# A change to a kernel

A Trainium2 kernel in Tile. Each change is traced through the code before it is run; then its result is given, and at the end why.

## The inputs

The reference program's inputs, by name, type and shape:

~~~text
x: float32 [4, 1024, 256]
ctx_1024: float32 [4, 77, 256]
_lenS2: int32 [4]
L0_attn_ln_w: float32 [256]
L0_attn_ln_b: float32 [256]
L0_attn_Wq: float32 [256, 256]
L0_attn_Wk: float32 [256, 256]
L0_attn_Wv: float32 [256, 512]
L0_attn_conv_q: float32 [256, 4]
L0_attn_conv_k: float32 [256, 4]
L0_attn_conv_v: float32 [512, 4]
L0_attn_Wb: float32 [256, 4]
L0_attn_Wa: float32 [256, 4]
L0_attn_A_log: float32 [4]
L0_attn_dt_bias: float32 [4]
L0_attn_Wg: float32 [256, 512]
L0_attn_norm_w: float32 [128]
L0_attn_Wo: float32 [512, 256]
L0_xattn_Wq: float32 [256, 1024]
L0_xattn_Wk: float32 [256, 1024]
L0_xattn_Wv: float32 [256, 1024]
L0_xattn_Wo: float32 [1024, 256]
L0_xattn_q_norm_w: float32 [64]
L0_xattn_k_norm_w: float32 [64]
L0_ffn_router_w: float32 [8, 256]
L0_ffn_gate_w: float32 [8, 256, 512]
L0_ffn_gate_b: float32 [8, 512]
L0_ffn_up_w: float32 [8, 256, 512]
L0_ffn_up_b: float32 [8, 512]
L0_ffn_down_w: float32 [8, 512, 256]
L0_ffn_down_b: float32 [8, 256]
~~~

## The kernel

This version passes the check below. Parts that the changes do not touch are left out, as marked.

~~~python
from contextlib import ExitStack
from itertools import chain
import numpy as np
import concourse.bass as bass
import concourse.tile as tile
from concourse import mybir
from concourse._compat import with_exitstack
F32 = mybir.dt.float32
I32 = mybir.dt.int32
AF = mybir.ActivationFunctionType
ALU = mybir.AluOpType
AX = mybir.AxisListType
PSUM = bass.MemoryType.PSUM
P = 128
B, T, D = 4, 1024, 256
NS = T // P
KC = D // P
H, HK, HV = 4, 64, 128
DV = H * HV
NCH = (2 * D + DV) // P
NQK = 2 * D // P
KCONV = 4
HALO = KCONV - 1
XH, XD, SC = 16, 64, 77
XC = XH * XD // P
NE, FF = 8, 512
FC = FF // P
EPS = 1e-5
Q = 32
NQ = P // Q
NT = (2 * B * T + NE * (P - 1)) // P
STRIDE = B * T + P
NROW = NE * STRIDE + NE * P
EW = 2 * KC * FF + FC * D
B_G, B_U, B_D = 0, NE * FF, 2 * NE * FF
C_LNW, C_LNB = 0, KC
C_CONV = 2 * KC
C_XQ = C_CONV + NCH * KCONV
C_XK = C_XQ + 1
C_GB = C_XK + 1
C_UB = C_GB + NE * FC
NCOLS = C_UB + NE * FC
R_ALOG, R_DT, R_NW = 0, H, 2 * H
NROWS = 2 * H + HV
K_ID, K_LE, K_GT, K_NGE, K_ONE = range(5)
NSQ = 5
N_POS, N_PART, N_HEAD = 0, SC, SC + 1
N_LT = N_HEAD + 2
N_FREE = N_LT + NE * NE
N_STEP = N_FREE + NE
N_UNIT = N_STEP + max(NT, B * T // P)
NNARROW = N_UNIT + Q * Q // 2
# ... lines 53 to 74 left out
def kernel_body(ctx: ExitStack, tc: tile.TileContext, a: dict, out: bass.AP):
    nc = tc.nc
    mm = nc.tensor.matmul
    def bc(ap, shape):
        return ap.to_broadcast(shape)
    const = ctx.enter_context(tc.tile_pool(name="const", bufs=1))
    ps_pool = ctx.enter_context(tc.tile_pool(name="ps", bufs=8, space=PSUM))
    def bank(name):
        return ps_pool.tile([P, 512], F32, tag="bank", name=name)
    sq = const.tile([P, NSQ, P], F32, name="sq")
    nc.sync.dma_start(out=sq, in_=a["consts"])
    nw = const.tile([P, N_UNIT], F32, name="nw")
    nc.sync.dma_start(out=nw, in_=a["narrow"][:, 0:N_UNIT])
    cols = const.tile([P, NCOLS], F32, name="cols")
    nc.sync.dma_start(out=cols, in_=a["cols"])
    rows = const.tile([P, NROWS], F32, name="rows")
    nc.sync.dma_start(out=rows, in_=a["rows"])
    ident, le, gt, nge, ones = (sq[:, n, :] for n in (K_ID, K_LE, K_GT, K_NGE, K_ONE))
    rw = const.tile([P, KC, NE], F32, name="rw")
    nc.scalar.dma_start(out=rw, in_=a["rwT"].rearrange("(c p) e -> p c e", p=P))
    nhalf = const.tile([P, XH], F32, name="nhalf")
    nc.gpsimd.memset(nhalf, -0.5)
    phalf = const.tile([P, B], F32, name="phalf")
# ... lines 98 to 100 left out
    bd = tc.dram_tile([2 * NE * FC, P], F32, name="bd")
    pbr = bank("pbr")
    nc.tensor.transpose(pbr[0 : 2 * NE * FC, 0:P], cols[:, C_GB:NCOLS], ident)
    br = const.tile([2 * NE * FC, P], F32, name="br")
    nc.vector.tensor_copy(br, pbr[0 : 2 * NE * FC, 0:P])
    nc.sync.dma_start(out=bd, in_=br)
    zero = const.tile([P, 1, D], F32, name="zero")
# ... lines 108 to 113 left out
    xd = tc.dram_tile([NS * B * P, D], F32, name="xd")
    def tokens(i, src=None):
        if src is None:
            return xd[i * B * P : (i + 1) * B * P, :].rearrange("(b p) d -> p b d", b=B)
        return src[:, i * P : (i + 1) * P, :].rearrange("b p d -> p b d")
    def rsqrt(pool, src, n, eps, scale, name):
        r = pool.tile([P, n], F32, tag=name, name=name, bufs=4)
        nc.vector.tensor_scalar(r, src, scale, eps, ALU.mult, ALU.add)
        nc.gpsimd.tensor_tensor(r, r, nhalf[:, :n], ALU.pow)
        return r
    def layernorm(pool, dst, src, name):
        st = pool.tile([P, 6], F32, tag=f"st{name}", name=f"st{name}", bufs=4)
        mv = pool.tile([P, 2], F32, tag=f"mv{name}", name=f"mv{name}", bufs=4)
        nc.vector.bn_stats(st, src)
        nc.vector.bn_aggr(mv, st)
        r = rsqrt(pool, mv[:, 1:2], 1, EPS, 1.0, f"rs{name}")
        nc.vector.tensor_scalar(dst, src, mv[:, 0:1], r, ALU.subtract, ALU.mult)
    def interleave(*gens):
        gens = list(gens)
        while gens:
            for g in list(gens):
                if next(g, gens) is gens:
                    gens.remove(g)
    scan_scope, proj_scope = ExitStack(), ExitStack()
    wp = scan_scope.enter_context(tc.tile_pool(name="dw", bufs=1))
    wk = scan_scope.enter_context(tc.tile_pool(name="dwk", bufs=2))
    slab = scan_scope.enter_context(tc.tile_pool(name="dslab", bufs=3))
    pj = proj_scope.enter_context(tc.tile_pool(name="pj", bufs=1, side="right"))
    wqkv = pj.tile([P, KC, NCH * P], F32, name="wqkv")
    wba = pj.tile([P, KC, 2 * H], F32, name="wba")
    off = 0
# ... lines 145 to 150 left out
    wg = wp.tile([P, KC, DV], F32, name="wg")
    nc.scalar.dma_start(out=wg, in_=a["L0_attn_Wg"].rearrange("(c p) n -> p c n", p=P))
    wo = wp.tile([P, H, D], F32, name="wo")
# ... lines 154 to 156 left out
    nwc = wp.tile([P, 1], F32, name="nwc")
# ... lines 158 to 161 left out
    nega = pj.tile([P, H], F32, name="nega")
# ... lines 163 to 165 left out
    for b in range(B):
        s = wp.tile([P, 2, 2 * HV], F32, tag=f"state{b}", name=f"state{b}")
        nc.gpsimd.memset(s, 0.0)
        state.append(s)
    before = []
# ... lines 171 to 191 left out
    def project(i, made):
        made["x"] = xi = slab.tile([P, B, D], F32, tag="xi", name="xi", bufs=3)
        nc.sync.dma_start(out=xi, in_=tokens(i, a["x"]))
        nT = slab.tile([P, KC, B, HALO + P], F32, tag="nT", name="nT")
# ... lines 196 to 201 left out
        for b in range(B):
            n = pj.tile([P, D], F32, tag="nrm", name="nrm", bufs=4)
# ... lines 204 to 232 left out
        def small(name):
            return slab.tile([P, B, H], F32, tag=name, name=name)
# ... lines 235 to 245 left out
        nc.scalar.activation(u, u, AF.Exp, scale=-1.0)
# ... lines 247 to 268 left out
        ex = slab.tile([P, 3, B, H], F32, tag="ex", name="ex")
        nc.scalar.activation(ex.rearrange("p n b h -> p (n b h)"), pd[:, 0 : 3 * B * H], AF.Exp)
        el = slab.tile([P, B, 2], F32, tag="el", name="el")
# ... lines 272 to 275 left out
        qw = slab.tile([P, B, 2, H], F32, tag="qw", name="qw")
        nc.vector.tensor_copy(qw[:, :, 0, :], ex[:, 0])
        nc.vector.tensor_scalar_mul(qw[:, :, 1, :], ex[:, 0], -1.0)
        kq = [slab.tile([P, 2, B, P], F32, tag=f"kq{r}", name="kq", bufs=3) for r in range(2)]
        pss = bank("pss")
        for r in range(2):
            for n in range(2):
                yield from convolve(kq[r][:, n], (1 - n) * 2 + r, nT)
                sqr = wk.tile([P, B, P], F32, tag="sqr", name="sqr", bufs=3)
# ... lines 285 to 305 left out
    def values(made):
        made["v"] = v = [slab.tile([P, B, P], F32, tag=f"v{c}", name="v", bufs=2) for c in range(H)]
        for c in range(H):
            yield from convolve(v[c], NQK + c, made["nT"])
    def work(name, shape, **kw):
        return wk.tile(shape, F32, tag=name, name=name, **kw)
# ... lines 312 to 319 left out
        mm(pe, lhsT=gt, rhs=ee[:, :, 1, :], start=True, stop=True)
# ... lines 321 to 348 left out
    def blocks(i, made):
        n = NQ * B * H
        mine = slice((i % 2) * n, (i % 2 + 1) * n)
        def diagonal(x, j):
            return x[j * Q : (j + 1) * Q, :, j * Q : (j + 1) * Q]
        def kept(x, j):
            r0 = (i % 2) * n + j * B * H
            return x[r0 : r0 + B * H, :].rearrange("h (s t) -> s h t", s=Q)
        for j in range(NQ):
            nc.sync.dma_start(out=kept(ab, j), in_=diagonal(made["bp"][:, 0], j))
        am = slab.tile([P, Q, Q], F32, tag="am", name="am", bufs=1)
        for half in range(2):
# ... lines 361 to 363 left out
        ut = slab.tile([P, Q // 2, Q], F32, tag="ut", name="ut", bufs=1)
        pr = slab.tile([P, Q // 2, Q], F32, tag="pr", name="pr", bufs=1)
# ... lines 366 to 377 left out
        for half in range(2):
# ... lines 379 to 437 left out
    def scan(i, b, made):
        tt, bp = made["tt"][:, b * H : (b + 1) * H], made["bp"][:, 1, b * H : (b + 1) * H]
        nT, kq = made["nT"], made["kq"]
        pt = bank("ptok")
# ... lines 442 to 488 left out
        py = bank("py")
# ... lines 490 to 546 left out
        so = slab.tile([P, H], F32, tag="so", name="so", bufs=4)
# ... lines 548 to 552 left out
        for kc in range(KC):
# ... lines 554 to 572 left out
        px = bank("px")
# ... lines 574 to 582 left out
    for j in range(2):
        tt = wp.tile([P, B * H, P], F32, tag=f"tt{j}", name=f"tt{j}")
        nc.gpsimd.memset(tt, 0.0)
        tts.append(tt)
    def prepared(i):
        made[i]["bp"] = slab.tile([P, 2, B * H, P], F32, tag="bp", name="bp", bufs=2)
        made[i]["tt"] = tts[i % 2]
        gens = [prepare(i, b, made[i]) for b in range(B)]
        interleave(*(chain(*gens[n::2]) for n in range(2)))
        blocks(i, made[i])
    def inverted(i):
        gens = [invert(b, made[i]) for b in range(B)]
        interleave(*(chain(*gens[n::2]) for n in range(2)))
    def scans(i):
        return [
            chain(scan(i, b, made[i]), scan(i, b + 1, made[i])) for b in range(0, B, 2)
        ]
    interleave(project(0, made[0]))
    prepared(0)
    interleave(values(made[0]), project(1, made[1]))
    inverted(0)
    for i in range(NS - 1):
        prepared(i + 1)
        ahead = [project(i + 2, made[i + 2])] if i + 2 < NS else []
        interleave(*scans(i), chain(values(made[i + 1]), *ahead))
        inverted(i + 1)
    proj_scope.close()
    xw_scope, xkv_scope = ExitStack(), ExitStack()
    xkv = xkv_scope.enter_context(tc.tile_pool(name="xkv", bufs=1, side="right"))
    xwk = xkv.tile([P, KC, XH * XD], F32, name="xwk")
    xwv = xkv.tile([P, KC, XH * XD], F32, name="xwv")
    def xload(w, n):
        nc.sync.dma_start(out=w, in_=a[f"L0_xattn_{n}"].rearrange("(c p) n -> p c n", p=P))
    xload(xwk, "Wk")
    xload(xwv, "Wv")
    interleave(*scans(NS - 1))
    scan_scope.close()
    keep = ctx.enter_context(tc.tile_pool(name="keep", bufs=1))
    xw = xw_scope.enter_context(tc.tile_pool(name="xw", bufs=1))
    xwq = xw.tile([P, KC, XH * XD], F32, name="xwq")
    xwo = xw.tile([P, XC, D], F32, name="xwo")
    xload(xwq, "Wq")
    xload(xwo, "Wo")
    xs = []
    for i in range(NS):
        xt = keep.tile([P, B, D], F32, tag=f"xs{i}", name=f"xs{i}")
        nc.sync.dma_start(out=xt, in_=tokens(i))
        xs.append(xt)
    x_scope = ExitStack()
    xk = x_scope.enter_context(tc.tile_pool(name="xk", bufs=1))
    xp = x_scope.enter_context(tc.tile_pool(name="xp", bufs=2))
    kbd = xk.tile([P, XC, B, 2 * SC], F32, name="kbd")
    nc.gpsimd.memset(kbd, 0.0)
    vs = xk.tile([SC, B, XH * XD], F32, name="vs")
    ctx_scope = ExitStack()
    cp = ctx_scope.enter_context(tc.tile_pool(name="cp", bufs=2))
    cx = cp.tile([SC, B, D], F32, name="cx", bufs=1)
    nc.sync.dma_start(out=cx, in_=a["ctx_1024"].rearrange("b s d -> s b d"))
    leni = cp.tile([P, B], I32, name="leni", bufs=1)
    nc.sync.dma_start(out=leni, in_=a["lens"])
    lens = xk.tile([P, B], F32, name="lens")
    nc.vector.tensor_copy(lens, leni)
    alive = xk.tile([SC, B], F32, name="alive")
    nc.vector.tensor_scalar(alive, lens[:SC], nw[:SC, N_PART : N_PART + 1], None, ALU.is_gt)
    bias = xk.tile([P, B, SC], F32, name="bias")
    for b in range(B):
        nc.vector.tensor_scalar(
            bias[:, b, :], nw[:, N_POS : N_POS + SC], lens[:, b : b + 1], -1e9, ALU.is_ge, ALU.mult
        )
    wqk = xk.tile([P, 1], F32, name="wqk")
    nc.vector.tensor_tensor(wqk, cols[:, C_XQ : C_XQ + 1], cols[:, C_XK : C_XK + 1], ALU.mult)
    cT = cp.tile([P, KC, B * SC], F32, name="cT", bufs=1)
    for c in range(KC):
        pt = bank("pc")
        for b in range(B):
            nc.tensor.transpose(
# ... lines 659 to 661 left out
    def context(b):
        def projected(w, j):
            ps = bank("pkv")
            for kc in range(KC):
                mm(
                    ps[:SC, :],
                    lhsT=cT[:, kc, b * SC : (b + 1) * SC],
                    rhs=w[:, kc, j * 512 : (j + 1) * 512],
                    start=kc == 0,
                    stop=kc == KC - 1,
                )
            return ps[:SC, :]
        for j in range(2):
            pv = projected(xwv, j)
            yield
            nc.scalar.copy(vs[:, b, j * 512 : (j + 1) * 512], pv)
        for j in range(2):
            pk = projected(xwk, j)
            yield
            pk3 = pk.rearrange("p (h d) -> p h d", d=XD)
            ksq = cp.tile([SC, XH // 2, XD], F32, tag="ksq", name="ksq")
            nc.scalar.activation(ksq, pk3, AF.Square)
            ks = cp.tile([SC, XH // 2], F32, tag="ks", name="ks")
            nc.vector.tensor_reduce(ks, ksq, AX.X, ALU.add)
            kr = cp.tile([SC, XH // 2], F32, tag="kr", name="kr")
            nc.vector.tensor_scalar(kr, ks, 1.0 / XD, EPS, ALU.mult, ALU.add)
            nc.gpsimd.tensor_tensor(kr, kr, nhalf[:SC, : XH // 2], ALU.pow)
            nc.gpsimd.tensor_scalar_mul(kr, kr, alive[:, b : b + 1])
            kn = cp.tile([SC, XH // 2, XD], F32, tag="kn", name="kn", bufs=4)
            nc.vector.tensor_tensor(kn, pk3, bc(kr.unsqueeze(2), [SC, XH // 2, XD]), ALU.mult)
            yield
            pt = bank("pkt")
            for c in range(4):
                nc.tensor.transpose(
                    pt[:, c * SC : (c + 1) * SC],
                    kn[:, 2 * c : 2 * c + 2, :].rearrange("p h d -> p (h d)"),
                    ident[:SC, :SC],
                )
            yield
            for q in range(2):
                r = slice(q * XD, (q + 1) * XD)
                nc.vector.tensor_scalar_mul(
                    kbd[r, 4 * j : 4 * j + 4, b, q * SC : (q + 1) * SC],
                    pt[r, 0 : 4 * SC].rearrange("p (c s) -> p c s", s=SC),
                    wqk[r],
                )
    interleave(*(context(b) for b in range(B)))
    ctx_scope.close()
    xkv_scope.close()
    xq = x_scope.enter_context(tc.tile_pool(name="xq", bufs=2))
    def queries(i, t):
        xT = xp.tile([P, KC, B * P], F32, tag="xT", name="xT", bufs=1)
        for c in range(KC):
            pt = bank("pxt")
            for b in range(B):
                nc.tensor.transpose(
                    pt[:, b * P : (b + 1) * P], xs[i][:, b, c * P : (c + 1) * P], ident
                )
            yield
            nc.scalar.copy(xT[:, c, :], pt)
        t["qT"] = qT = xq.tile([P, XC, B * P], F32, tag="qT", name="qT")
        pss = bank("pss")
        for c in range(XC):
            pp = bank("pq")
            for kc in range(KC):
                mm(
                    pp,
                    lhsT=xwq[:, kc, c * P : (c + 1) * P],
                    rhs=xT[:, kc, :],
                    start=kc == 0,
                    stop=kc == KC - 1,
                )
            yield
            nc.scalar.copy(qT[:, c, :], pp)
            qsq = xp.tile([P, B * P], F32, tag="qsq", name="qsq")
            nc.scalar.activation(qsq, pp, AF.Square)
            yield
            for b in range(B):
                mm(
                    pss[:, b * XH + 2 * c : b * XH + 2 * c + 2],
                    lhsT=qsq[:, b * P : (b + 1) * P],
                    rhs=nw[:, N_HEAD : N_HEAD + 2],
                    start=True,
                    stop=True,
                )
        ss = xp.tile([P, B, XH], F32, tag="qss", name="qss")
        nc.vector.tensor_copy(ss.rearrange("p b h -> p (b h)"), pss[:, 0 : B * XH])
        t["ss"] = ss
    def attend(i, b, t):
        rq = rsqrt(xp, t["ss"][:, b, :], XH, XD * EPS, 1.0, "rq")
        sc = xq.tile([P, XH, SC], F32, tag="sc", name="sc", bufs=4)
        for c0, n in ((0, 3), (3, 3), (6, 2)):
            ps = bank("psc")
            for c in range(c0, c0 + n):
                mm(
                    ps[:, (c - c0) * 2 * SC : (c - c0 + 1) * 2 * SC],
                    lhsT=t["qT"][:, c, b * P : (b + 1) * P],
                    rhs=kbd[:, c, b, :],
                    start=True,
                    stop=True,
                )
            yield
            nc.vector.tensor_tensor(
                sc[:, 2 * c0 : 2 * (c0 + n), :],
                ps[:, 0 : n * 2 * SC].rearrange("p (h s) -> p h s", s=SC),
                bc(rq[:, 2 * c0 : 2 * (c0 + n)].unsqueeze(2), [P, 2 * n, SC]),
                ALU.mult,
            )
        nc.gpsimd.tensor_tensor(sc, sc, bc(bias[:, b : b + 1, :], [P, XH, SC]), ALU.add)
        yield
        top = xp.tile([P, XH], F32, tag="top", name="top", bufs=4)
        nc.vector.tensor_reduce(top, sc, AX.X, ALU.max)
        nc.vector.tensor_tensor(sc, sc, bc(top.unsqueeze(2), [P, XH, SC]), ALU.subtract)
        nc.scalar.activation(sc, sc, AF.Exp)
        yield
        den = xp.tile([P, XH], F32, tag="den", name="den", bufs=4)
        nc.vector.tensor_reduce(den, sc, AX.X, ALU.add)
        nc.vector.reciprocal(den, den)
        nc.gpsimd.tensor_tensor(sc, sc, bc(den.unsqueeze(2), [P, XH, SC]), ALU.mult)
        yield
        oT = xp.tile([P, XC, P], F32, tag="oT", name="oT", bufs=4)
        for g in range(4):
            pt = bank("pat")
            for h in range(4):
                nc.tensor.transpose(pt[:SC, h * P : (h + 1) * P], sc[:, 4 * g + h, :], ident)
            yield
            aT = xp.tile([SC, 4, P], F32, tag="aT", name="aT", bufs=3)
            if g % 2:
                nc.scalar.copy(aT.rearrange("p h t -> p (h t)"), pt[:SC, :])
            else:
                nc.vector.tensor_copy(aT.rearrange("p h t -> p (h t)"), pt[:SC, :])
            po = bank("pav")
            for h in range(4):
                r = slice((h % 2) * XD, (h % 2 + 1) * XD)
                mm(
                    po[r, (h // 2) * P : (h // 2 + 1) * P],
                    lhsT=vs[:, b, (4 * g + h) * XD : (4 * g + h + 1) * XD],
                    rhs=aT[:, h, :],
                    start=True,
                    stop=True,
                )
            yield
            nc.scalar.copy(oT[:, 2 * g : 2 * g + 2, :].rearrange("p c t -> p (c t)"), po[:, 0 : 2 * P])
        px = bank("pxo")
        for c in range(XC):
            mm(px[:, 0:D], lhsT=oT[:, c, :], rhs=xwo[:, c, :], start=c == 0, stop=c == XC - 1)
        yield
        x2 = xp.tile([P, D], F32, tag="x2", name="x2")
        nc.vector.tensor_tensor(x2, xs[i][:, b, :], px[:, 0:D], ALU.add)
        layernorm(xp, xs[i][:, b, :], x2, "c")
    t = [{} for _ in range(NS)]
    interleave(queries(0, t[0]))
    for i in range(NS):
        ahead = [queries(i + 1, t[i + 1])] if i + 1 < NS else []
        interleave(*ahead, *(attend(i, b, t[i]) for b in range(B)))
    x_scope.close()
    xw_scope.close()
    ek = ctx.enter_context(tc.tile_pool(name="ek", bufs=1))
    r_scope = ExitStack()
    rp = r_scope.enter_context(tc.tile_pool(name="rp", bufs=1, side="right"))
    wall = ek.tile([P, NE * EW], F32, name="wall")
    for e in range(NE):
        for off, n, w in ((0, "gate_w", FF), (KC * FF, "up_w", FF), (2 * KC * FF, "down_w", D)):
            k = KC if w == FF else FC
            nc.sync.dma_start(
                out=wall[:, e * EW + off : e * EW + off + k * w].rearrange("p (c n) -> p c n", n=w),
                in_=a[f"L0_ffn_{n}"][e].rearrange("(c p) n -> p c n", p=P),
            )
    ball = ek.tile([P, B_D + NE * D], F32, name="ball")
    nc.scalar.dma_start(out=ball[:, 0:B_D].rearrange("p (n c) -> p n c", c=P), in_=bc(bd.rearrange("(o n) c -> o n c", o=1), [P, 2 * NE * FC, P]))
    nc.scalar.dma_start(out=ball[:, B_D:], in_=bc(a["L0_ffn_down_b"].rearrange("(o e) d -> o (e d)", o=1), [P, NE * D]))
    def tiles():
        def t(name, shape, dt=F32):
            return rp.tile(shape, dt, name=name)
        full = t("full", [P, NE, T * B // P])
        nt, upto = t("nt", [P, NE]), t("upto", [P, NE])
        steps = nw[:, N_STEP : N_STEP + T * B // P].unsqueeze(1)
        count = t("count", [P, NE])
        nc.vector.tensor_tensor(count, free, nw[:, N_FREE : N_FREE + NE], ALU.subtract)
        nc.vector.tensor_tensor(
            full, bc(count.unsqueeze(2), [P, NE, T * B // P]), bc(steps, [P, NE, T * B // P]), ALU.is_gt
        )
        nc.vector.tensor_reduce(nt, full, AX.X, ALU.add)
        sq8 = t("sq8", [P, NE, NE])
        lt = nw[:, N_LT : N_LT + NE * NE].rearrange("p (e j) -> p e j", e=NE)
        nc.vector.tensor_tensor(sq8, bc(nt.unsqueeze(1), [P, NE, NE]), lt, ALU.mult)
        nc.vector.tensor_reduce(upto, sq8, AX.X, ALU.add)
        nc.vector.tensor_tensor(upto, upto, nt, ALU.add)
        past = t("past", [P, NT, NE])
        number = bc(nw[:, N_STEP : N_STEP + NT].unsqueeze(2), [P, NT, NE])
        nc.vector.scalar_tensor_tensor(
            past, number, 1.0 / P, bc(upto.unsqueeze(1), [P, NT, NE]), ALU.mult, ALU.is_ge
        )
        ex_, row = t("tex", [P, NT]), t("trow", [P, NT])
        nc.vector.tensor_reduce(ex_, past, AX.X, ALU.add)
        nc.vector.tensor_tensor(past, past, bc(nt.unsqueeze(1), [P, NT, NE]), ALU.mult)
        nc.vector.tensor_reduce(row, past, AX.X, ALU.add)
        nc.vector.scalar_tensor_tensor(
            row, row, -1.0 * P, nw[:, N_STEP : N_STEP + NT], ALU.mult, ALU.add
        )
        nc.vector.scalar_tensor_tensor(row, ex_, 1.0 * STRIDE, row, ALU.mult, ALU.add)
        nc.vector.tensor_scalar_min(ex_, ex_, NE - 1.0)
        ei, ri = (ek.tile([P, NT], I32, name=n) for n in ("ei", "ri"))
        nc.vector.tensor_copy(ei, ex_)
        nc.vector.tensor_copy(ri, row)
        n = NS * B * 2
        flat = at.rearrange("p i b k -> p (i b k)")
        gap = t("gap", [P, n, NE])
        behind = nw[:, N_FREE : N_FREE + NE]
        nc.vector.tensor_scalar(nt, nt, 1.0 * P, -1.0 * STRIDE, ALU.mult, ALU.add)
        nc.vector.scalar_tensor_tensor(
            gap, bc(flat.unsqueeze(2), [P, n, NE]), -1.0 * STRIDE, bc(behind.unsqueeze(1), [P, n, NE]), ALU.add, ALU.is_gt
        )
        nc.vector.tensor_tensor(gap, gap, bc(nt.unsqueeze(1), [P, n, NE]), ALU.mult)
        moved = t("moved", [P, n])
        nc.vector.tensor_reduce(moved, gap, AX.X, ALU.add)
        nc.vector.tensor_tensor(flat, flat, moved, ALU.add)
        nc.vector.tensor_copy(found, at)
        return ei, ri
    slots, found = (ek.tile([P, NS, B, 2], I32, name=n) for n in ("slots", "found"))
    at = ek.tile([P, NS, B, 2], F32, name="at")
    share = ek.tile([P, NS, B, 2], F32, name="share")
    free = ek.tile([P, NE], F32, name="free")
    nc.vector.tensor_copy(free, nw[:, N_FREE : N_FREE + NE])
    def route(i):
        xT = rp.tile([P, KC, B * P], F32, tag="xT", name="xT3")
        for c in range(KC):
            pt = bank("pet")
            for b in range(B):
                nc.tensor.transpose(
                    pt[:, b * P : (b + 1) * P], xs[i][:, b, c * P : (c + 1) * P], ident
                )
            nc.scalar.copy(xT[:, c, :], pt)
        pr = bank("pr")
        lg = pr[:, 0 : B * NE].rearrange("p (b e) -> p b e", b=B)
        for b in range(B):
            for c in range(KC):
                mm(
                    lg[:, b, :],
                    lhsT=xT[:, c, b * P : (b + 1) * P],
                    rhs=rw[:, c, :],
                    start=c == 0,
                    stop=c == KC - 1,
                )
        pw = rp.tile([P, B, NE], F32, tag="pw", name="pw")
        red = rp.tile([P, B], F32, tag="red", name="red")
        def over(x):
            return bc(x.unsqueeze(2), [P, B, NE])
        nc.vector.tensor_reduce(red, lg, AX.X, ALU.max)
        nc.vector.tensor_tensor(pw, lg, over(red), ALU.subtract)
        nc.scalar.activation(pw, pw, AF.Exp)
        nc.vector.tensor_reduce(red, pw, AX.X, ALU.add)
        nc.vector.reciprocal(red, red)
        nc.vector.tensor_tensor(pw, pw, over(red), ALU.mult)
        big, same = (rp.tile([P, B, NE, NE], F32, tag=n, name=n) for n in ("big", "same"))
        pj_, pe_ = bc(pw.unsqueeze(2), [P, B, NE, NE]), bc(pw.unsqueeze(3), [P, B, NE, NE])
        lt = nw[:, N_LT : N_LT + NE * NE].rearrange("p (o e j) -> p o e j", o=1, e=NE)
# ... lines 919 to 922 left out
        rank = rp.tile([P, B, NE], F32, tag="rank", name="rank")
        nc.vector.tensor_reduce(rank, big, AX.X, ALU.add)
        sel = rp.tile([P, 3, B, NE], F32, tag="sel", name="sel")
# ... lines 926 to 928 left out
        got = rp.tile([P, B, 2, NE], F32, tag="got", name="got")
# ... lines 930 to 952 left out
        place = rp.tile([P, B, NE], F32, tag="place", name="place")
        nc.vector.tensor_tensor(
            place,
            pc[:, 0:n].rearrange("p (b e) -> p b e", b=B),
            bc(free.unsqueeze(1), [P, B, NE]),
            ALU.add,
        )
        nc.vector.tensor_tensor(free, free, pn[:, 0:NE], ALU.add)
        nc.vector.tensor_tensor(got, pair, bc(place.unsqueeze(2), [P, B, 2, NE]), ALU.mult)
        nc.vector.tensor_reduce(at[:, i], got, AX.X, ALU.add)
        nc.vector.tensor_copy(slots[:, i], at[:, i])
        for b in range(B):
            for k in range(2):
                ins = nc.gpsimd.indirect_dma_start(
                    out=xg,
                    out_offset=bass.IndirectOffsetOnAxis(ap=slots[:, i, b, k : k + 1], axis=0),
                    in_=xs[i][:, b, :],
# ... lines 970 to 972 left out
    def apart(ins, group):
        ins = getattr(ins, "ins", ins)
        tc.declare_no_dep(ins, group=group, reason="rows of its own")
        tc.add_to_no_dep_group(group, ins)
    for i in range(NS):
        route(i)
    ei, ri = tiles()
    behind = ek.tile([P, NE], I32, name="behind")
    nc.vector.tensor_scalar_add(free, free, 1.0)
    nc.vector.tensor_copy(behind, free)
    for e in range(NE):
        row = nc.values_load(
            behind[0:1, e : e + 1], engines=(mybir.EngineType.SP,), min_val=0, max_val=NROW - P,
            skip_runtime_bounds_check_because="within the expert's rows and the tile behind them",
        )
        apart(nc.sync.dma_start(out=xg[bass.ds(row, P), :], in_=zero[:, 0, :]), "scatter")
    r_scope.close()
    ep = ctx.enter_context(tc.tile_pool(name="ep", bufs=2))
    SP, PE, DVE = (mybir.EngineType.SP, mybir.EngineType.PE, mybir.EngineType.DVE)
    st = [{} for _ in range(NT)]
    def fetch(j):
        t = st[j]
        t["row"] = nc.values_load(
            ri[0:1, j : j + 1], engines=(SP,), min_val=0, max_val=NROW - P,
            skip_runtime_bounds_check_because="a row of its table",
        )
        t["x"] = ep.tile([P, D], F32, tag="mx", name="mx", bufs=4)
        nc.sync.dma_start(out=t["x"], in_=xg[bass.ds(t["row"], P), :])
    def turned(j):
        t = st[j]
        pt = bank("pmx")
        for c in range(KC):
            nc.tensor.transpose(pt[:, c * P : (c + 1) * P], t["x"][:, c * P : (c + 1) * P], ident)
        t["xT"] = ep.tile([P, KC, P], F32, tag="mxT", name="mxT", bufs=3)
        nc.scalar.copy(t["xT"].rearrange("p c n -> p (c n)"), pt[:, 0 : KC * P])
    def hidden(j):
# ... lines 1009 to 1014 left out
        for ps, off in ((pg, 0), (pu, KC * FF)):
# ... lines 1016 to 1023 left out
        sg = ep.tile([P, FF], F32, tag="sg", name="sge", bufs=2)
# ... lines 1025 to 1027 left out
        t["h"] = ep.tile([P, FF], F32, tag="mh", name="mh", bufs=2)
        nc.vector.tensor_tensor(t["h"], pu, sg, ALU.mult)
    def turn_h(j):
        t = st[j]
        pt = bank("pmh")
        for f in range(FC):
            nc.tensor.transpose(pt[:, f * P : (f + 1) * P], t["h"][:, f * P : (f + 1) * P], ident)
        t["hT"] = ep.tile([P, FC, P], F32, tag="mhT", name="mhT", bufs=2)
        nc.scalar.copy(t["hT"].rearrange("p c n -> p (c n)"), pt)
    def down(j):
        t = st[j]
        e = t["e"]
        px = bank("pdn")
        for f in range(FC):
            mm(
                px[:, 0:D],
                lhsT=t["hT"][:, f, :],
                rhs=wall[:, bass.ds(e * EW + 2 * KC * FF + f * D, D)],
                start=f == 0,
                stop=f == FC - 1,
            )
        y = ep.tile([P, D], F32, tag="my", name="my", bufs=3)
        nc.vector.tensor_tensor(y, px[:, 0:D], ball[:, bass.ds(e * D + B_D, D)], ALU.add)
        nc.sync.dma_start(out=yg[j * P : (j + 1) * P, :], in_=y)
    for j in range(-3, NT + 2):
        for step, ahead in ((fetch, 3), (hidden, 0), (turn_h, -1), (turned, 1), (down, -1)):
            if 0 <= j + ahead < NT:
                step(j + ahead)
    def combine(i):
        for b in range(B):
            x = xs[i][:, b, :]
            for k in range(2):
                g = ep.tile([P, D], F32, tag="part", name="part", bufs=4)
                nc.gpsimd.indirect_dma_start(
                    out=g,
                    out_offset=None,
                    in_=yg,
                    in_offset=bass.IndirectOffsetOnAxis(ap=found[:, i, b, k : k + 1], axis=0),
                )
                nc.vector.scalar_tensor_tensor(
                    x, g, share[:, i, b, k : k + 1], x, ALU.mult, ALU.add
                )
            layernorm(ep, x, x, "d")
        nc.sync.dma_start(out=out[:, i * P : (i + 1) * P, :].rearrange("b p d -> p b d"), in_=xs[i])
    for i in range(NS):
        combine(i)
_WHOLE = [
# ... lines 1075 to 1087 left out
    "L0_ffn_down_w",
    "L0_ffn_down_b",
]
def _laid_out(inputs):
    g = {k: np.asarray(v) for k, v in inputs.items()}
    def columns(v, n):
        return np.asarray(v).reshape(n, P).T
    conv = np.concatenate([g[f"L0_attn_conv_{n}"] for n in "qkv"], axis=0)
    cols = np.concatenate(
        [
# ... lines 1098 to 1100 left out
            np.tile(g["L0_xattn_q_norm_w"], P // XD).reshape(P, 1),
            np.tile(g["L0_xattn_k_norm_w"], P // XD).reshape(P, 1),
# ... lines 1103 to 1107 left out
    row = np.concatenate([g["L0_attn_A_log"], g["L0_attn_dt_bias"], g["L0_attn_norm_w"]])
    arrays = {k: g[k] for k in _WHOLE}
    arrays["cols"] = cols
    arrays["rows"] = np.tile(row[None, :], (P, 1))
    arrays["lens"] = np.tile(g["_lenS2"][None, :], (P, 1))
# ... lines 1113 to 1116 left out
def kernel(**inputs):
# ... lines 1118 to 1121 left out
    args = {
        k[3:]: nc.dram_tensor(k, v.shape, mybir.dt.from_np(v.dtype), kind="ExternalInput").ap()
        for k, v in arrays.items()
    }
    out = nc.dram_tensor("out_0", (B, T, D), F32, kind="ExternalOutput").ap()
# ... lines 1127 to 1131 left out
~~~

## The check

Each version is built for the chip and then run in the instruction-level simulator with its race detector on. The run must end, and the outputs must be finite and agree with the reference within bounds. A version can fail by a data race, a semaphore race, a deadlock, NaN or inf, wrong values, a read of memory that it has not written, or a refusal by the build. The simulator fills memory that was never written with NaN and refuses most reads of bytes that still belong to an earlier tile. Tile gives a tile its slot at its first write; tiles of one tag take their slots in the order in which the code first writes them, while other ready work may be reordered; a deadlock over slots is found when the kernel is built.

## Change 1, to the kernel above

~~~diff
--- before.py
+++ after.py
@@ -617,20 +617,21 @@
     xload(xwv, "Wv")
     interleave(*scans(NS - 1))
     scan_scope.close()
-    keep = ctx.enter_context(tc.tile_pool(name="keep", bufs=1))
+    ek = ctx.enter_context(tc.tile_pool(name="ek", bufs=1))
+    wall = ek.tile([P, NE * EW], F32, name="wall")
     xw = xw_scope.enter_context(tc.tile_pool(name="xw", bufs=1))
     xwq = xw.tile([P, KC, XH * XD], F32, name="xwq")
     xwo = xw.tile([P, XC, D], F32, name="xwo")
     xload(xwq, "Wq")
     xload(xwo, "Wo")
-    xs = []
-    for i in range(NS):
-        xt = keep.tile([P, B, D], F32, tag=f"xs{i}", name=f"xs{i}")
-        nc.sync.dma_start(out=xt, in_=tokens(i))
-        xs.append(xt)
+    def slab_in(pool, i):
+        xs = pool.tile([P, B, D], F32, tag="xs", name="xs", bufs=3)
+        nc.sync.dma_start(out=xs, in_=tokens(i))
+        return xs
     x_scope = ExitStack()
     xk = x_scope.enter_context(tc.tile_pool(name="xk", bufs=1))
-    xp = x_scope.enter_context(tc.tile_pool(name="xp", bufs=2))
+    sp = x_scope.enter_context(tc.tile_pool(name="sp", bufs=1))
+    slabs = [slab_in(sp, i) for i in range(2)]
     kbd = xk.tile([P, XC, B, 2 * SC], F32, name="kbd")
     nc.gpsimd.memset(kbd, 0.0)
     vs = xk.tile([SC, B, XH * XD], F32, name="vs")
@@ -707,85 +708,100 @@
                 )
     interleave(*(context(b) for b in range(B)))
     ctx_scope.close()
+    for e in range(NE):
+        for off, n, w in ((0, "gate_w", FF), (KC * FF, "up_w", FF), (2 * KC * FF, "down_w", D)):
+            k = KC if w == FF else FC
+            nc.sync.dma_start(
+                out=wall[:, e * EW + off : e * EW + off + k * w].rearrange("p (c n) -> p c n", n=w),
+                in_=a[f"L0_ffn_{n}"][e].rearrange("(c p) n -> p c n", p=P),
+            )
     xkv_scope.close()
-    xq = x_scope.enter_context(tc.tile_pool(name="xq", bufs=2))
-    def queries(i, t):
-        xT = xp.tile([P, KC, B * P], F32, tag="xT", name="xT", bufs=1)
+    xp = x_scope.enter_context(tc.tile_pool(name="xp", bufs=2))
+    rp = x_scope.enter_context(tc.tile_pool(name="rp", bufs=1))
+    HH = XH // 2
+    def attend(i, b, xs):
+        x = xs[:, b, :]
+        pt = bank("pxt")
         for c in range(KC):
-            pt = bank("pxt")
-            for b in range(B):
-                nc.tensor.transpose(
-                    pt[:, b * P : (b + 1) * P], xs[i][:, b, c * P : (c + 1) * P], ident
-                )
-            yield
-            nc.scalar.copy(xT[:, c, :], pt)
-        t["qT"] = qT = xq.tile([P, XC, B * P], F32, tag="qT", name="qT")
-        pss = bank("pss")
+            nc.tensor.transpose(pt[:, c * P : (c + 1) * P], x[:, c * P : (c + 1) * P], ident)
+        yield
+        xT = xp.tile([P, KC, P], F32, tag="xT", name="xT")
+        nc.scalar.copy(xT.rearrange("p c t -> p (c t)"), pt[:, 0 : KC * P])
+        oT = xp.tile([P, XC, P], F32, tag="oT", name="oT")
+        for half in range(2):
+            yield from heads(b, half, xT, oT[:, half * XC // 2 : (half + 1) * XC // 2])
+        px = bank("pxo")
         for c in range(XC):
-            pp = bank("pq")
-            for kc in range(KC):
+            mm(px[:, 0:D], lhsT=oT[:, c, :], rhs=xwo[:, c, :], start=c == 0, stop=c == XC - 1)
+        yield
+        nc.vector.tensor_tensor(x, x, px[:, 0:D], ALU.add)
+        layernorm(xp, x, x, "c")
+    def heads(b, half, xT, oT):
+        pq = bank("pq")
+        for kc in range(KC):
+            mm(
+                pq,
+                lhsT=xT[:, kc, :],
+                rhs=xwq[:, kc, half * HH * XD : (half + 1) * HH * XD],
+                start=kc == 0,
+                stop=kc == KC - 1,
+            )
+        yield
+        pq3 = pq.rearrange("p (h d) -> p h d", d=XD)
+        qs = xp.tile([P, HH, XD], F32, tag="qs", name="qs", bufs=3)
+        nc.scalar.activation(qs, pq3, AF.Square)
+        rq = xp.tile([P, HH], F32, tag="rq", name="rq", bufs=4)
+        nc.vector.tensor_reduce(rq, qs, AX.X, ALU.add)
+        nc.vector.tensor_scalar_add(rq, rq, XD * EPS)
+        nc.gpsimd.tensor_tensor(rq, rq, nhalf[:, :HH], ALU.pow)
+        yield
+        qs = xp.tile([P, HH, XD], F32, tag="qs", name="qs", bufs=3)
+        nc.vector.tensor_tensor(qs, pq3, bc(rq.unsqueeze(2), [P, HH, XD]), ALU.mult)
+        pt = bank("pqt")
+        for c in range(HH // 2):
+            nc.tensor.transpose(
+                pt[:, c * P : (c + 1) * P],
+                qs[:, 2 * c : 2 * c + 2, :].rearrange("p h d -> p (h d)"),
+                ident,
+            )
+        yield
+        qT = xp.tile([P, HH // 2, P], F32, tag="qT", name="qT")
+        nc.scalar.copy(qT.rearrange("p c t -> p (c t)"), pt)
+        sc = xp.tile([P, HH, SC], F32, tag="sc", name="sc", bufs=3)
+        ntop = xp.tile([P, HH], F32, tag="ntop", name="ntop", bufs=4)
+        den = xp.tile([P, HH], F32, tag="den", name="den", bufs=4)
+        for g in range(2):
+            ps = bank("psc")
+            for c in range(2):
                 mm(
-                    pp,
-                    lhsT=xwq[:, kc, c * P : (c + 1) * P],
-                    rhs=xT[:, kc, :],
-                    start=kc == 0,
-                    stop=kc == KC - 1,
-                )
-            yield
-            nc.scalar.copy(qT[:, c, :], pp)
-            qsq = xp.tile([P, B * P], F32, tag="qsq", name="qsq")
-            nc.scalar.activation(qsq, pp, AF.Square)
-            yield
-            for b in range(B):
-                mm(
-                    pss[:, b * XH + 2 * c : b * XH + 2 * c + 2],
-                    lhsT=qsq[:, b * P : (b + 1) * P],
-                    rhs=nw[:, N_HEAD : N_HEAD + 2],
+                    ps[:, c * 2 * SC : (c + 1) * 2 * SC],
+                    lhsT=qT[:, 2 * g + c, :],
+                    rhs=kbd[:, half * XC // 2 + 2 * g + c, b, :],
                     start=True,
                     stop=True,
                 )
-        ss = xp.tile([P, B, XH], F32, tag="qss", name="qss")
-        nc.vector.tensor_copy(ss.rearrange("p b h -> p (b h)"), pss[:, 0 : B * XH])
-        t["ss"] = ss
-    def attend(i, b, t):
-        rq = rsqrt(xp, t["ss"][:, b, :], XH, XD * EPS, 1.0, "rq")
-        sc = xq.tile([P, XH, SC], F32, tag="sc", name="sc", bufs=4)
-        for c0, n in ((0, 3), (3, 3), (6, 2)):
-            ps = bank("psc")
-            for c in range(c0, c0 + n):
-                mm(
-                    ps[:, (c - c0) * 2 * SC : (c - c0 + 1) * 2 * SC],
-                    lhsT=t["qT"][:, c, b * P : (b + 1) * P],
-                    rhs=kbd[:, c, b, :],
-                    start=True,
-                    stop=True,
-                )
             yield
             nc.vector.tensor_tensor(
-                sc[:, 2 * c0 : 2 * (c0 + n), :],
-                ps[:, 0 : n * 2 * SC].rearrange("p (h s) -> p h s", s=SC),
-                bc(rq[:, 2 * c0 : 2 * (c0 + n)].unsqueeze(2), [P, 2 * n, SC]),
-                ALU.mult,
-            )
-        nc.gpsimd.tensor_tensor(sc, sc, bc(bias[:, b : b + 1, :], [P, XH, SC]), ALU.add)
-        yield
-        top = xp.tile([P, XH], F32, tag="top", name="top", bufs=4)
-        nc.vector.tensor_reduce(top, sc, AX.X, ALU.max)
-        nc.vector.tensor_tensor(sc, sc, bc(top.unsqueeze(2), [P, XH, SC]), ALU.subtract)
-        nc.scalar.activation(sc, sc, AF.Exp)
-        yield
-        den = xp.tile([P, XH], F32, tag="den", name="den", bufs=4)
-        nc.vector.tensor_reduce(den, sc, AX.X, ALU.add)
+                sc[:, 4 * g : 4 * g + 4, :],
+                ps[:, 0 : 4 * SC].rearrange("p (h s) -> p h s", s=SC),
+                bc(bias[:, b : b + 1, :], [P, 4, SC]),
+                ALU.add,
+            )
+        nc.vector.tensor_reduce(ntop, sc, AX.X, ALU.max, negate=True)
+        for h in range(HH):
+            nc.scalar.activation(
+                sc[:, h], sc[:, h], AF.Exp, bias=ntop[:, h : h + 1], accum_out=den[:, h : h + 1]
+            )
+        yield
         nc.vector.reciprocal(den, den)
-        nc.gpsimd.tensor_tensor(sc, sc, bc(den.unsqueeze(2), [P, XH, SC]), ALU.mult)
-        yield
-        oT = xp.tile([P, XC, P], F32, tag="oT", name="oT", bufs=4)
-        for g in range(4):
+        nc.gpsimd.tensor_tensor(sc, sc, bc(den.unsqueeze(2), [P, HH, SC]), ALU.mult)
+        yield
+        for g in range(2):
             pt = bank("pat")
             for h in range(4):
                 nc.tensor.transpose(pt[:SC, h * P : (h + 1) * P], sc[:, 4 * g + h, :], ident)
             yield
-            aT = xp.tile([SC, 4, P], F32, tag="aT", name="aT", bufs=3)
+            aT = xp.tile([SC, 4, P], F32, tag="aT", name="aT")
             if g % 2:
                 nc.scalar.copy(aT.rearrange("p h t -> p (h t)"), pt[:SC, :])
             else:
@@ -793,103 +809,28 @@
             po = bank("pav")
             for h in range(4):
                 r = slice((h % 2) * XD, (h % 2 + 1) * XD)
+                v0 = (half * HH + 4 * g + h) * XD
                 mm(
                     po[r, (h // 2) * P : (h // 2 + 1) * P],
-                    lhsT=vs[:, b, (4 * g + h) * XD : (4 * g + h + 1) * XD],
+                    lhsT=vs[:, b, v0 : v0 + XD],
                     rhs=aT[:, h, :],
                     start=True,
                     stop=True,
                 )
             yield
             nc.scalar.copy(oT[:, 2 * g : 2 * g + 2, :].rearrange("p c t -> p (c t)"), po[:, 0 : 2 * P])
-        px = bank("pxo")
-        for c in range(XC):
-            mm(px[:, 0:D], lhsT=oT[:, c, :], rhs=xwo[:, c, :], start=c == 0, stop=c == XC - 1)
-        yield
-        x2 = xp.tile([P, D], F32, tag="x2", name="x2")
-        nc.vector.tensor_tensor(x2, xs[i][:, b, :], px[:, 0:D], ALU.add)
-        layernorm(xp, xs[i][:, b, :], x2, "c")
-    t = [{} for _ in range(NS)]
-    interleave(queries(0, t[0]))
-    for i in range(NS):
-        ahead = [queries(i + 1, t[i + 1])] if i + 1 < NS else []
-        interleave(*ahead, *(attend(i, b, t[i]) for b in range(B)))
-    x_scope.close()
-    xw_scope.close()
-    ek = ctx.enter_context(tc.tile_pool(name="ek", bufs=1))
-    r_scope = ExitStack()
-    rp = r_scope.enter_context(tc.tile_pool(name="rp", bufs=1, side="right"))
-    wall = ek.tile([P, NE * EW], F32, name="wall")
-    for e in range(NE):
-        for off, n, w in ((0, "gate_w", FF), (KC * FF, "up_w", FF), (2 * KC * FF, "down_w", D)):
-            k = KC if w == FF else FC
-            nc.sync.dma_start(
-                out=wall[:, e * EW + off : e * EW + off + k * w].rearrange("p (c n) -> p c n", n=w),
-                in_=a[f"L0_ffn_{n}"][e].rearrange("(c p) n -> p c n", p=P),
-            )
-    ball = ek.tile([P, B_D + NE * D], F32, name="ball")
-    nc.scalar.dma_start(out=ball[:, 0:B_D].rearrange("p (n c) -> p n c", c=P), in_=bc(bd.rearrange("(o n) c -> o n c", o=1), [P, 2 * NE * FC, P]))
-    nc.scalar.dma_start(out=ball[:, B_D:], in_=bc(a["L0_ffn_down_b"].rearrange("(o e) d -> o (e d)", o=1), [P, NE * D]))
-    def tiles():
-        def t(name, shape, dt=F32):
-            return rp.tile(shape, dt, name=name)
-        full = t("full", [P, NE, T * B // P])
-        nt, upto = t("nt", [P, NE]), t("upto", [P, NE])
-        steps = nw[:, N_STEP : N_STEP + T * B // P].unsqueeze(1)
-        count = t("count", [P, NE])
-        nc.vector.tensor_tensor(count, free, nw[:, N_FREE : N_FREE + NE], ALU.subtract)
-        nc.vector.tensor_tensor(
-            full, bc(count.unsqueeze(2), [P, NE, T * B // P]), bc(steps, [P, NE, T * B // P]), ALU.is_gt
-        )
-        nc.vector.tensor_reduce(nt, full, AX.X, ALU.add)
-        sq8 = t("sq8", [P, NE, NE])
-        lt = nw[:, N_LT : N_LT + NE * NE].rearrange("p (e j) -> p e j", e=NE)
-        nc.vector.tensor_tensor(sq8, bc(nt.unsqueeze(1), [P, NE, NE]), lt, ALU.mult)
-        nc.vector.tensor_reduce(upto, sq8, AX.X, ALU.add)
-        nc.vector.tensor_tensor(upto, upto, nt, ALU.add)
-        past = t("past", [P, NT, NE])
-        number = bc(nw[:, N_STEP : N_STEP + NT].unsqueeze(2), [P, NT, NE])
-        nc.vector.scalar_tensor_tensor(
-            past, number, 1.0 / P, bc(upto.unsqueeze(1), [P, NT, NE]), ALU.mult, ALU.is_ge
-        )
-        ex_, row = t("tex", [P, NT]), t("trow", [P, NT])
-        nc.vector.tensor_reduce(ex_, past, AX.X, ALU.add)
-        nc.vector.tensor_tensor(past, past, bc(nt.unsqueeze(1), [P, NT, NE]), ALU.mult)
-        nc.vector.tensor_reduce(row, past, AX.X, ALU.add)
-        nc.vector.scalar_tensor_tensor(
-            row, row, -1.0 * P, nw[:, N_STEP : N_STEP + NT], ALU.mult, ALU.add
-        )
-        nc.vector.scalar_tensor_tensor(row, ex_, 1.0 * STRIDE, row, ALU.mult, ALU.add)
-        nc.vector.tensor_scalar_min(ex_, ex_, NE - 1.0)
-        ei, ri = (ek.tile([P, NT], I32, name=n) for n in ("ei", "ri"))
-        nc.vector.tensor_copy(ei, ex_)
-        nc.vector.tensor_copy(ri, row)
-        n = NS * B * 2
-        flat = at.rearrange("p i b k -> p (i b k)")
-        gap = t("gap", [P, n, NE])
-        behind = nw[:, N_FREE : N_FREE + NE]
-        nc.vector.tensor_scalar(nt, nt, 1.0 * P, -1.0 * STRIDE, ALU.mult, ALU.add)
-        nc.vector.scalar_tensor_tensor(
-            gap, bc(flat.unsqueeze(2), [P, n, NE]), -1.0 * STRIDE, bc(behind.unsqueeze(1), [P, n, NE]), ALU.add, ALU.is_gt
-        )
-        nc.vector.tensor_tensor(gap, gap, bc(nt.unsqueeze(1), [P, n, NE]), ALU.mult)
-        moved = t("moved", [P, n])
-        nc.vector.tensor_reduce(moved, gap, AX.X, ALU.add)
-        nc.vector.tensor_tensor(flat, flat, moved, ALU.add)
-        nc.vector.tensor_copy(found, at)
-        return ei, ri
     slots, found = (ek.tile([P, NS, B, 2], I32, name=n) for n in ("slots", "found"))
     at = ek.tile([P, NS, B, 2], F32, name="at")
     share = ek.tile([P, NS, B, 2], F32, name="share")
     free = ek.tile([P, NE], F32, name="free")
     nc.vector.tensor_copy(free, nw[:, N_FREE : N_FREE + NE])
-    def route(i):
+    def route(i, xs):
         xT = rp.tile([P, KC, B * P], F32, tag="xT", name="xT3")
         for c in range(KC):
             pt = bank("pet")
             for b in range(B):
                 nc.tensor.transpose(
-                    pt[:, b * P : (b + 1) * P], xs[i][:, b, c * P : (c + 1) * P], ident
+                    pt[:, b * P : (b + 1) * P], xs[:, b, c * P : (c + 1) * P], ident
                 )
             nc.scalar.copy(xT[:, c, :], pt)
         pr = bank("pr")
@@ -966,7 +907,7 @@
                 ins = nc.gpsimd.indirect_dma_start(
                     out=xg,
                     out_offset=bass.IndirectOffsetOnAxis(ap=slots[:, i, b, k : k + 1], axis=0),
-                    in_=xs[i][:, b, :],
+                    in_=xs[:, b, :],
                     in_offset=None,
                 )
                 apart(ins, "scatter")
@@ -975,7 +916,74 @@
         tc.declare_no_dep(ins, group=group, reason="rows of its own")
         tc.add_to_no_dep_group(group, ins)
     for i in range(NS):
-        route(i)
+        if i + 2 < NS:
+            slabs.append(slab_in(sp, i + 2))
+        gens = [attend(i, b, slabs[i]) for b in range(B)]
+        interleave(*(chain(*gens[n::2]) for n in range(2)))
+        route(i, slabs[i])
+        nc.sync.dma_start(out=tokens(i), in_=slabs[i])
+    x_scope.close()
+    xw_scope.close()
+    r_scope = ExitStack()
+    rp = r_scope.enter_context(tc.tile_pool(name="rt", bufs=1, side="right"))
+    bl = ctx.enter_context(tc.tile_pool(name="bl", bufs=1))
+    ball = bl.tile([P, B_D + NE * D], F32, name="ball")
+    nc.scalar.dma_start(
+        out=ball[:, 0:B_D].rearrange("p (n c) -> p n c", c=P),
+        in_=bc(bd.rearrange("(o n) c -> o n c", o=1), [P, 2 * NE * FC, P]),
+    )
+    nc.scalar.dma_start(
+        out=ball[:, B_D:],
+        in_=bc(a["L0_ffn_down_b"].rearrange("(o e) d -> o (e d)", o=1), [P, NE * D]),
+    )
+    def tiles():
+        def t(name, shape, dt=F32):
+            return rp.tile(shape, dt, name=name)
+        full = t("full", [P, NE, T * B // P])
+        nt, upto = t("nt", [P, NE]), t("upto", [P, NE])
+        steps = nw[:, N_STEP : N_STEP + T * B // P].unsqueeze(1)
+        count = t("count", [P, NE])
+        nc.vector.tensor_tensor(count, free, nw[:, N_FREE : N_FREE + NE], ALU.subtract)
+        nc.vector.tensor_tensor(
+            full, bc(count.unsqueeze(2), [P, NE, T * B // P]), bc(steps, [P, NE, T * B // P]), ALU.is_gt
+        )
+        nc.vector.tensor_reduce(nt, full, AX.X, ALU.add)
+        sq8 = t("sq8", [P, NE, NE])
+        lt = nw[:, N_LT : N_LT + NE * NE].rearrange("p (e j) -> p e j", e=NE)
+        nc.vector.tensor_tensor(sq8, bc(nt.unsqueeze(1), [P, NE, NE]), lt, ALU.mult)
+        nc.vector.tensor_reduce(upto, sq8, AX.X, ALU.add)
+        nc.vector.tensor_tensor(upto, upto, nt, ALU.add)
+        past = t("past", [P, NT, NE])
+        number = bc(nw[:, N_STEP : N_STEP + NT].unsqueeze(2), [P, NT, NE])
+        nc.vector.scalar_tensor_tensor(
+            past, number, 1.0 / P, bc(upto.unsqueeze(1), [P, NT, NE]), ALU.mult, ALU.is_ge
+        )
+        ex_, row = t("tex", [P, NT]), t("trow", [P, NT])
+        nc.vector.tensor_reduce(ex_, past, AX.X, ALU.add)
+        nc.vector.tensor_tensor(past, past, bc(nt.unsqueeze(1), [P, NT, NE]), ALU.mult)
+        nc.vector.tensor_reduce(row, past, AX.X, ALU.add)
+        nc.vector.scalar_tensor_tensor(
+            row, row, -1.0 * P, nw[:, N_STEP : N_STEP + NT], ALU.mult, ALU.add
+        )
+        nc.vector.scalar_tensor_tensor(row, ex_, 1.0 * STRIDE, row, ALU.mult, ALU.add)
+        nc.vector.tensor_scalar_min(ex_, ex_, NE - 1.0)
+        ei, ri = (ek.tile([P, NT], I32, name=n) for n in ("ei", "ri"))
+        nc.vector.tensor_copy(ei, ex_)
+        nc.vector.tensor_copy(ri, row)
+        n = NS * B * 2
+        flat = at.rearrange("p i b k -> p (i b k)")
+        gap = t("gap", [P, n, NE])
+        behind = nw[:, N_FREE : N_FREE + NE]
+        nc.vector.tensor_scalar(nt, nt, 1.0 * P, -1.0 * STRIDE, ALU.mult, ALU.add)
+        nc.vector.scalar_tensor_tensor(
+            gap, bc(flat.unsqueeze(2), [P, n, NE]), -1.0 * STRIDE, bc(behind.unsqueeze(1), [P, n, NE]), ALU.add, ALU.is_gt
+        )
+        nc.vector.tensor_tensor(gap, gap, bc(nt.unsqueeze(1), [P, n, NE]), ALU.mult)
+        moved = t("moved", [P, n])
+        nc.vector.tensor_reduce(moved, gap, AX.X, ALU.add)
+        nc.vector.tensor_tensor(flat, flat, moved, ALU.add)
+        nc.vector.tensor_copy(found, at)
+        return ei, ri
     ei, ri = tiles()
     behind = ek.tile([P, NE], I32, name="behind")
     nc.vector.tensor_scalar_add(free, free, 1.0)
@@ -1054,8 +1062,9 @@
             if 0 <= j + ahead < NT:
                 step(j + ahead)
     def combine(i):
+        xs = slab_in(ep, i)
         for b in range(B):
-            x = xs[i][:, b, :]
+            x = xs[:, b, :]
             for k in range(2):
                 g = ep.tile([P, D], F32, tag="part", name="part", bufs=4)
                 nc.gpsimd.indirect_dma_start(
@@ -1068,7 +1077,7 @@
                     x, g, share[:, i, b, k : k + 1], x, ALU.mult, ALU.add
                 )
             layernorm(ep, x, x, "d")
-        nc.sync.dma_start(out=out[:, i * P : (i + 1) * P, :].rearrange("b p d -> p b d"), in_=xs[i])
+        nc.sync.dma_start(out=out[:, i * P : (i + 1) * P, :].rearrange("b p d -> p b d"), in_=xs)
     for i in range(NS):
         combine(i)
 _WHOLE = [
~~~

### Trace

1. The hunks in order.
- Hunk 1: pool `keep` goes; `ek` and `wall` move up, below `xw`. `xs0..7` become one tag `xs`, bufs=3, in new pool `sp`; slabs 0 and 1 load early.
- Hunk 2: the `wall` loads move to before `xkv_scope.close()`. Pools `xp` and `rp` open in `x_scope`. `queries` and `attend` become `attend` plus `heads`, working in halves of 8 heads, with tags `xT, oT, qs, rq, qT, sc, ntop, den, aT`. `ball` and `tiles()` leave this place; `route` takes `xs`.
- Hunk 3: the scatter reads `xs[:, b, :]`.
- Hunk 4: the loop loads slab i+2, attends, routes and stores to `tokens(i)`; then come pools `rt` (right) and `bl`, `ball`, and `tiles()`.
- Hunks 5 and 6: `combine` reloads its slab from `xd` through `ep`, and stores it.

2. Pool nesting. Left stack: `const`, `ek`, `xw`, `xk`, `sp`, `cp`. `ctx_scope.close()` pops `cp` from the top, then `xp` and `rp` are pushed. `x_scope.close()` pops rp, xp, sp, xk; then `xw` goes. `xkv` is on the right and closes alone. `slots`, `ei` and `behind` are made in `ek` while higher pools are open; `tts` in `wp` under an open `slab` has the same form. The nesting is last-in, first-out.

3. Space in the context phase, bytes per partition, rounded up to 32.
- const: 2560+896+416+544+64+64+32+512+1024 = 6112.
- ek: wall 8·3072·4 = 98304, four 256-byte tiles, free 32, ei and ri 576, behind 32: 99968.
- xw: 16384.
- xk: 19712+16384+32+32+1248+32 = 37440.
- sp: 3·4096 = 12288. These five make 172192.
- cp: 4096+32+2464+4096+64+64+8192 = 19008. xkv: 16384.
The total is 207584. The Trainium skill's SBUF page gives about 208 KiB, 212992. This phase has about 5,200 spare.

4. Space in the attend phase. xp: xT 2048, oT 8192, qs 6144, rq 128, qT 4096, sc 3·2464 = 7392, ntop and den 256, aT 4096, layernorm 384: 32736. rp: xT 4096, pw 128, red 32, big and same 2048, rank 128, sel 384, got 256, place 128: 7200. 172192+32736+7200 = 212128, which leaves about 700. Lines 98-100, 108-113 and 930-952 are partly left out and could hold a further tile. The printed tiles fit.

5. Later space: 6112+99968+ball 40960 = 147040. The printed `ep` tiles, xs 12288 included, come to about 39300. The total is near 186 KB, with room for `hidden`'s unseen tiles. The 32768 of `keep` is gone, so this phase shrinks.

6. Can the three slab slots jam or be overwritten? Slabs 0 and 1 are written first. Trip i=0 writes slab 2 in the third slot. Trip 1 writes slab 3, which needs slab 0's slot: its readers are route(0)'s transposes, eight scatters and the store `out=tokens(0), in_=slabs[0]`, all issued in trip 0. Trip 5 loads slab 7 over slab 4, finished in trip 4. Trips 6 and 7 load nothing. No release lies after the load that needs it.

7. Does `apart(ins, "scatter")` drop the wait of the slab load on a scatter's read? The declaration names the group; its members are scatters and the zero-row DMAs. The slab load is never added, so its write-after-read wait on the scatter stays. Scatter sources are written by layernorm's vector instruction, also outside the group.

8. DRAM `xd`. `slab_in` reads `tokens(i)`, the store writes it back, and `combine` reads it. `xd` is one `tc.dram_tile`, and Tile follows its accesses. The skill's DMA page says one queue does not order two DMAs, so the completion wait is needed; nothing printed exempts these from tracking. The store's data passes through the loaded slab, so it cannot precede the first load. `combine` gets post-attention rows, as before.

9. Names. `apart` and `heads` are defined before the loop calls them. `route` closes over `rp`, called before `rp` becomes pool "rt"; `tiles()` runs after. `combine` binds its own `xs`. `free` is updated by all eight routes before `tiles()` reads it. `wall` is written by its loads before `hidden`.

10. Tag rotation with two chains, b=0,2 and b=1,3, in step. qs: A-square slot 0, B-square 1, A-scaled 2, B-scaled wants 0, whose only reader, `tensor_reduce`, was issued before the yield. Next half: A-square wants 1, freed by B's reduce. aT bufs=2: A g0, B g0, A g1 wants slot 0, freed by A's g0 matmuls. qT: A half 1 wants the slot of A half 0, read by its four score matmuls earlier. sc with three and oT with two close alike; b=2's oT waits on b=0's `pxo` matmuls, already issued. No cycle.

11. PSUM. Each chain holds at most pq and pqt, or pat and pav, so four or five of eight banks. `pq` is 512 fp32, one bank. Square on ScalarE and the multiply on VectorE read one bank; Tile serializes engines on a bank. `psc` writes 0:154 and 154:308, each start and stop in one matmul, so clearing written-bits harms nothing. In `po`, h=2 clears bits of h=0's quadrants but leaves the data, and nothing accumulates later.

12. Query arithmetic. `pq`, made from `xwq` columns half·512.., holds heads half·8 to half·8+7 in token rows. `rq` = (sum + 64·EPS)^-0.5, the former scale including 1/8. Transpose c takes heads 2c, 2c+1 to rows 0-63 and 64-127. Score matmul g=1, c=1, half=1 uses qT[3] and kbd chunk 4+2+1 = 7, heads 14 and 15, stored in sc[6:8]. This agrees with `kbd[r, 4*j+c]`.

13. Softmax. `negate=True` gives -max; Exp evaluates sc - max, since the bias is added before the function. Scale is 1. `accum_out` sums 77 results into den[:, h]; the skill's activation page describes that sum along the free dimension. All eight den columns are written before `reciprocal`. A fully masked row holds equal -1e9 values and gives exp(0), as before. ScalarE bias is fp32 [P,1] in SBUF, legal.

14. Output. `half * XC // 2` is 0 then 4, so oT[0:4] and oT[4:8]. v0 for half 1, g 1, h 3 is 15·64 = 960, within 1024. pt[:SC] is copied, aT has 77 partitions matching vs. `px` sums all eight chunks after both halves. `tensor_tensor(x, x, px)` has one PSUM input, and the in-place layernorm reads statistics before the write.

15. GpSimd operands: rq, nhalf, sc and den are all SBUF. The new VectorE multiplies read one PSUM and one SBUF input each. No operand breaks the engine rules.

16. Weighing. The data paths and the slot order close. The riskiest new access is slab 3's load over slab 0, closed by the scatter reads and the store of trip 0 preceding it with tracked dependencies. What remains is the margin of about 700 bytes against unseen tiles, a possible build refusal but not an established one. The forecast is a pass.

Verdict before the run: it passes the check (chance of passing: 77 in 100).

### Result

The version passed the check. It also gave the right result on a Trainium2 chip.

## Why change 1 passed

A near version deadlocked:

~~~text
DeadlockException: Deadlock detected!
Tile xs_8988 (needed by I-8989, InstDMACopy from kernel.py::629) is waiting for a slot of tag 'xs' (without tag= or offset=, a tile's tag is its name) of pool 'sp' (bufs=3); all of that tag's slots are held by xs_8001, xs_8003, xs_8269.
Tile xT_8295 (needed by I-8296, InstTensorCopy from kernel.py::729) is waiting for a slot of tag 'xT' (without tag= or offset=, a tile's tag is its name) of pool 'xp' (bufs=2); all of that tag's slots are held by xT_8283, xT_8289.
If the tiles on a line above must be live at the same time, raise bufs= for their tag or give some of them another tag.
  line 1135, in kernel: with tile.TileContext(nc) as tc:
~~~

From that version to this one:

~~~diff
--- before.py
+++ after.py
@@ -919,5 +919,6 @@
         if i + 2 < NS:
             slabs.append(slab_in(sp, i + 2))
-        interleave(*(attend(i, b, slabs[i]) for b in range(B)))
+        gens = [attend(i, b, slabs[i]) for b in range(B)]
+        interleave(*(chain(*gens[n::2]) for n in range(2)))
         route(i, slabs[i])
         nc.sync.dma_start(out=tokens(i), in_=slabs[i])
~~~

The likeliest place to break is the two-slot tag `xT` in `xp`. Each `attend` writes one `xT`, and it stays live until the `pq` matmuls of its second half. The line `interleave(*(chain(*gens[n::2]) for n in range(2)))` runs b=0 then b=2 beside b=1 then b=3. At most two `xT` are live, and b=2's is written after b=0's `pxo` matmuls are issued.

The near version interleaved all four batches, so the third `xT` came first in code order, before b=0's second half. Its message shows this: xT_8295 waits while xT_8283 and xT_8289 hold both slots. The message does not print the return edge. It likely runs through first-write order: b=0's scaled `qs` comes after b=2's squared `qs`, which needs b=2's `pq` and so xT_8295. b=0's second half, which would free the slot, then never comes.

The other line, xs_8988 waiting on three slabs, is likely a consequence: slab 3 needs slab 0, whose trip cannot end. `bufs=3` is the same in both versions and passes here.

The rule is the stated Tile one: tiles of one tag are first written in code order, and a slot cycle stops the build.

The trace in hindsight. The forecast was right. Step 10 decided it: "two chains, b=0,2 and b=1,3, in step" and "b=2's oT waits on b=0's `pxo` matmuls, already issued". It never ran `xT`, the tag in the message; the same argument covers it. Step 16 ranked slab 3's load as riskiest, while the near message has an `xT` wait beneath it.

Step 4 is false in "partly left out": lines 98-100, 108-113 and 930-952 are wholly left out, and so are 919-922 and 926-928. Its sums recount to 212128 bytes and about 700 spare. The result settles that doubt: the kernel fits. Step 1 miscounts the hunks: the diff has seven, and it folds the second and third into one. Step 6 lists slab 0's readers too shortly: the transposes and the residual add of trip 0's `attend` also read it, though all are issued in that trip, so its conclusion stands. Steps 4 and 5 rested on left-out lines.

To carry over. When generators that share a pool are interleaved, count how many run at once against the bufs of each tag whose tile lives to a late stage, and check that no generator must first-write such a tile before the holder's last reader.
